# A change to a kernel

A Trainium2 kernel in raw Bass for eight cores. Each change is traced through the code before it is run; then its result is given, and at the end why.

## The inputs

The reference program's inputs, by name, type and shape, before any split over the cores:

~~~text
L0_attn_x: float32 [8, 2048, 1024]
L0_attn_Wq: float32 [1024, 1024]
L0_attn_Wk: float32 [1024, 1024]
L0_attn_Wv: float32 [1024, 1024]
L0_attn_Wo: float32 [1024, 1024]
L0_attn_gamma: float32 [1024]
L0_attn_beta: float32 [1024]
L0_attn_Wg1: float32 [1024, 64]
L0_attn_Wg2: float32 [64, 1024]
L0_ffn_W: float32 [1024, 1024]
L0_ffn_b: float32 [1024]
L0_ffn_lora_down: float32 [4, 100]
L0_ffn_lora_up: float32 [50, 4]
L0_ffn_down_aux: float32 [100, 1024]
L0_ffn_up_aux: float32 [1024, 50]
~~~

## The kernel

This version passes the check below.

~~~python
import numpy as np
import ml_dtypes
import concourse.bass as bass
import concourse.mybir as mybir
from concourse.bass_utils import run_bass_kernel_spmd
F32 = mybir.dt.float32
BF16 = mybir.dt.bfloat16
I32 = mybir.dt.int32
AF = mybir.ActivationFunctionType
ALU = mybir.AluOpType
T = 2048
E = 1024
H = 16
DH = 64
CH = 128
NCH = T // CH
NPAIR = H // 2
NTILE = T // 128
TB = 256
NB = T // TB
EPS = 1e-5
NRING = 6
WQ, WK, WV, WF, WO = range(5)
BF = np.dtype(ml_dtypes.bfloat16)
def A(ten, row0, col0, dims, rowcount=None):
    stride = ten.shape[1]
    if rowcount is None:
        rowcount = ten.shape[0] - row0
    return bass.AP(ten, row0 * stride + col0, [[stride, rowcount]] + list(dims))
def _build_slopes(n):
    def po2(m):
        start = 2.0 ** (-(2.0 ** (-(np.log2(m) - 3))))
        return [start * start ** i for i in range(m)]
    if np.log2(n).is_integer():
        return po2(n)
    closest = 2 ** int(np.floor(np.log2(n)))
    return po2(closest) + _build_slopes(2 * closest)[0::2][: n - closest]
def _consts():
    s = np.array(_build_slopes(H), dtype=np.float32)
    s = (s * np.float32(1.0 + 1e-5)).astype(np.float64)
    j = np.arange(CH, dtype=np.float64)
    diff = j[None, None, :] - j[None, :, None]
    m = np.where(diff >= 0, np.exp(-s[:, None, None] * diff), 0.0)
    maskt = np.zeros((CH, H * CH))
    for w in range(2):
        for r in range(2):
            for i in range(4):
                c0 = w * 1024 + r * 512 + i * 128
                maskt[:, c0:c0 + 128] = m[2 * (4 * w + i) + r]
    lamq = np.exp(-s[:, None] * (j + 1.0)[None, :])
    lamqb = np.zeros((128, NPAIR * CH))
    for p in range(NPAIR):
        lamqb[0:64, p * CH:(p + 1) * CH] = lamq[2 * p][None, :]
        lamqb[64:128, p * CH:(p + 1) * CH] = lamq[2 * p + 1][None, :]
    lamk = np.exp(-s[:, None] * (CH - 1.0 - j)[None, :])
    lamc = np.exp(-s * CH)
    lamcols = np.zeros((128, H + NPAIR))
    lamcols[:, 0:H] = lamk.T
    for p in range(NPAIR):
        lamcols[0:64, H + p] = lamc[2 * p]
        lamcols[64:128, H + p] = lamc[2 * p + 1]
    return dict(
        maskt=maskt.astype(BF), lamqb=lamqb.astype(BF),
        lamcols=lamcols.astype(BF).astype(np.float32), identb=np.eye(128, dtype=BF))
def block_steps(b, fill):
    g, h, t = 2 * b, 2 * b + 1, 2 * b + 4
    n = len(fill)
    at = {i: [] for i in range(-1, n)}
    at[-1] += [("t1", b + 1), ("s", g, 0)]
    if b <= 2:
        at[0] += [("nt", g - 1), ("s", g, 1), ("qkv", g), ("kt", g)]
        at[1] += [("y", g - 1)]
        at[3] += [("gd", b, 0), ("xst", t), ("xst", t + 1)]
        at[4] += [("gd", b, 1), ("xn", t), ("xn", t + 1)]
    else:
        at[-1] += [("gd", b, 0)]
        at[0] += [("s", g, 1), ("qkv", g), ("gd", b, 1), ("kt", g)]
    at[2] += [("sv", g), ("kvm", g), ("ost", g), ("kvd", g + 1)]
    at[5] += [("no", g)]
    at[6 if n > 12 else 7] += [("nt", g)]
    at[7] += [("s", h, 0)]
    if n > 12:
        at[8] += [("y", g)]
    if n == 20:
        at[9] += [("s", h, 1), ("qkv", h)]
        at[10] += [("kt", h)]
        at[11] += [("sv", h), ("kvm", h), ("ost", h), ("kvd", h + 1)]
        at[14] += [("no", h)]
        at[16] += [("nt", h)]
        at[18] += [("y", h)]
    elif n == 16:
        at[8] += [("s", h, 1), ("qkv", h), ("kt", h)]
        at[9] += [("sv", h), ("kvm", h), ("ost", h), ("kvd", h + 1)]
        at[11] += [("no", h)]
        at[13] += [("nt", h)]
        at[14] += [("y", h)]
    else:
        at[8] += [("y", g)]
        at[9] += [("kt", h), ("s", h, 1), ("qkv", h)]
        at[10] += [("sv", h), ("ost", h)]
        at[11] += [("kvm", h), ("kvd", h + 1)]
        at[11] += [("no", h)]
    if t < NTILE:
        at[(None, 6, 11, 4, 4, 4)[b]] += [("xt", t)]
        at[(None, 9, 13, 12, 12, 12)[b]] += [("xt", t + 1)]
    if b >= 2 and t + 2 < NTILE:
        at[12] += [("xst", t + 2)]
        at[13] += [("xst", t + 3), ("xn", t + 2)]
        at[14] += [("xn", t + 3)]
    at[{12: 5, 16: 9, 20: 9}[n]] += [("qh", g + 2)]
    at[{12: 10, 16: 11, 20: 13}[n]] += [("qh", h + 2)]
    s = list(at[-1])
    for i, u in enumerate(fill):
        s.append(u)
        s += at[i]
    return s
def four(kind, b):
    return [(kind, b, u) for u in range(4)]
def both(w):
    s = []
    for k in range(4):
        s += [("st", w, k, 1), ("st", w, k + 4, 0)]
    return s + [("st", w, k, 1) for k in range(4, 8)]
def make_steps():
    s = [("ld", WQ, 0), ("ld", WQ, 1), ("ld", WQ, 2), ("xst", 0), ("xst", 1), ("xn", 0), ("xt", 0),
         ("xn", 1), ("xt", 1), ("ld", WQ, 3), ("ld", WQ, 4), ("ld", WQ, 5), ("xst", 2), ("ld", WQ, 6),
         ("ld", WQ, 7), ("xst", 3), ("xn", 2), ("xn", 3)]
    s += [("ld", WK, k) for k in range(8)] + [("small",)] + [("ld", WF, k) for k in range(8)]
    s += [("st", WQ, 0, 0), ("st", WQ, 1, 0), ("xt", 2), ("st", WQ, 2, 0), ("xt", 3), ("st", WQ, 3, 0)]
    s += both(WQ) + [("lam",)]
    s += [("st", WK, k, 0) for k in range(4)] + both(WK) + [("half",)]
    s += [("ld", WV, 0), ("ld", WV, 1), ("ld", WV, 2), ("ld", WV, 3), ("ld", WV, 4), ("xst", 4), ("xst", 5), ("xn", 4), ("xn", 5)]
    s += [("ld", WV, k) for k in range(5, 8)]
    s += [("lp",), ("lu", 0), ("lu", 1), ("st", WF, 0, 0), ("t1", 0), ("st", WF, 1, 0), ("t1", 1),
          ("st", WF, 2, 0), ("st", WF, 3, 0)]
    s += both(WF)
    for k in range(8):
        s += [("st", WV, k, 0)]
        if k in (1, 2):
            s += [("xt", k + 3)]
        if k in (3, 4):
            s += [("gd", 0, k - 3)]
        if k >= 4:
            s += [("Q", 2, k - 4)]
    s += [("ld", WO, k) for k in range(6)] + [("qh", 0), ("kvd", 0), ("qh", 1), ("ld", WO, 6),
                                              ("ld", WO, 7)]
    s += [("s", 0, 0), ("V", 1, 0), ("s", 0, 1), ("qkv", 0), ("kt", 0), ("V", 1, 1),
          ("sv", 0), ("kvm", 0), ("ost", 0), ("kvd", 1), ("qh", 2), ("V", 1, 2), ("s", 1, 0), ("V", 1, 3),
          ("s", 1, 1), ("kt", 1), ("no", 0), ("K", 2, 0), ("nt", 0), ("K", 2, 1), ("qkv", 1), ("sv", 1),
          ("kvm", 1), ("ost", 1), ("kvd", 2), ("qh", 3), ("K", 2, 2), ("y", 0), ("K", 2, 3),
          ("no", 1)]
    s += block_steps(1, four("V", 2) + four("O", 0) + four("F", 2))
    for b in range(2, NB - 3):
        s += block_steps(b, four("Q", b + 1) + four("O", b - 1) + four("F", b + 1) + four("K", b + 1)
                         + four("V", b + 1))
    for b in range(NB - 3, NB - 1):
        s += block_steps(b, four("Q", b + 1) + four("O", b - 1) + four("K", b + 1) + four("V", b + 1))
    b = NB - 1
    g, h = 2 * b, 2 * b + 1
    s += [("s", g, 0), ("F", b - 1, 0), ("s", g, 1), ("qkv", g), ("kt", g), ("F", b - 1, 1),
          ("sv", g), ("ost", g), ("gd", b, 0), ("s", h, 0), ("F", b - 1, 2), ("F", b - 1, 3),
          ("s", h, 1), ("gd", b, 1), ("kvm", g), ("O", b - 1, 0), ("no", g), ("O", b - 1, 1),
          ("qkv", h), ("F", b, 0), ("sv", h), ("ost", h), ("F", b, 1), ("O", b - 1, 2), ("nt", g),
          ("O", b - 1, 3), ("y", g), ("no", h), ("F", b, 2), ("nt", h), ("F", b, 3), ("y", h),
          ("OL", 0, 0), ("OL", 0, 1)] + [("OM", v) for v in range(4)]
    return s
def build():
    nc = bass.Bass("TRN2", target_bir_lowering=False)
    dx = nc.dram_tensor("x", [T, E], F32, kind="ExternalInput").ap()
    dxt = nc.dram_tensor("xt", [NB * 128, 2048], F32, kind="ExternalInput").ap()
    dws = [nc.dram_tensor(n, [E, E], F32, kind="ExternalInput").ap()
           for n in ("wq", "wk", "wv", "wt", "wo")]
    dwg1 = nc.dram_tensor("wg1", [128, 512], F32, kind="ExternalInput").ap()
    dwg2 = nc.dram_tensor("wg2", [128, 512], F32, kind="ExternalInput").ap()
    dcol = nc.dram_tensor("cols", [128, 48], F32, kind="ExternalInput").ap()
    ddaux = nc.dram_tensor("daux", [100, E + 64], F32, kind="ExternalInput").ap()
    duaux = nc.dram_tensor("uauxt", [50, E + 128], F32, kind="ExternalInput").ap()
    dmaskt = nc.dram_tensor("maskt", [128, H * CH], BF16, kind="ExternalInput").ap()
    dlamqb = nc.dram_tensor("lamqb", [128, 1024], BF16, kind="ExternalInput").ap()
    didb = nc.dram_tensor("identb", [128, 128], BF16, kind="ExternalInput").ap()
    dy = nc.dram_tensor("y", [NB * 128, 2048], F32, kind="ExternalOutput").ap()
    cur = 16768
    off = {}
    def mk(name, shape, dt, at=None):
        nonlocal cur
        size = shape[1] * (2 if dt == BF16 else 4)
        if at is None:
            cur = (cur + 63) // 64 * 64
            at = cur
            cur += size
        off[name] = at
        return nc.alloc_sbuf_tensor_at(name, shape, dt, offset=at)
    WS = [mk(n, [128, 8192], BF16) for n in ("WQ", "WK", "WV", "WF", "WO")]
    WG1 = mk("WG1", [128, 1024], BF16)
    WG2 = mk("WG2", [128, 512], BF16)
    RING = [mk(f"RING{i}", [128, 1024], F32) for i in range(NRING)]
    XN = [mk(f"XN{i}", [128, 1024], BF16) for i in range(2)]
    XNT = [mk(f"XNT{i}", [128, 2048], BF16) for i in range(3)]
    QT = [mk(f"QT{i}", [128, 2048], BF16) for i in range(3)]
    KT = [mk(f"KT{i}", [128, 2048], BF16) for i in range(2)]
    VO = [mk(f"VO{i}", [128, 2048], BF16) for i in range(2)]
    G = [mk(f"G{i}", [128, 2048], BF16) for i in range(2)]
    TH = mk("TH", [128, 2048], F32)
    UN = mk("UN", [128, 1024], BF16)
    YT = mk("YT", [128, 2048], BF16)
    SAB = mk("SAB", [128, 2048], BF16)
    QH = [mk(f"QH{i}", [128, 1024], BF16) for i in range(2)]
    KTM = mk("KTM", [128, 1024], BF16)
    KVS = [mk(f"KVS{i}", [128, 512], BF16) for i in range(2)]
    KVD = mk("KVD", [128, 512], BF16)
    ON = mk("ON", [128, 1024], BF16)
    SG = [mk(f"SG{i}", [128, 512], F32) for i in range(2)]
    MASKT = mk("MASKT", [128, 2048], BF16)
    LAMQB = mk("LAMQB", [128, 1024], BF16)
    LAMKB = mk("LAMKB", [128, 1024], BF16)
    LAMCB = mk("LAMCB", [128, 512], BF16)
    IDB = mk("IDB", [128, 128], BF16)
    WARM = mk("WARM", [128, 1], BF16)
    TD = [mk(f"TD{i}", [128, 512], BF16) for i in range(2)]
    U4 = mk("U4", [128, 1024], BF16)
    COLS = mk("COLS", [128, 48], F32)
    HALF = mk("HALF", [128, 16], F32)
    BSX = [mk(f"BSX{i}", [128, 12], F32) for i in range(2)]
    BSO = [mk(f"BSO{i}", [128, 12], F32) for i in range(2)]
    MVX = [mk(f"MVX{i}", [128, 2], F32) for i in range(2)]
    RSX = [mk(f"RSX{i}", [128, 1], F32) for i in range(2)]
    MVO = [mk(f"MVO{i}", [128, 2], F32) for i in range(2)]
    RSO = [mk(f"RSO{i}", [128, 2], F32) for i in range(2)]
    VEX = [mk(f"VEX{i}", [128, 1], F32) for i in range(2)]
    VEO = [mk(f"VEO{i}", [128, 1], F32) for i in range(2)]
    EXPO = mk("EXPO", [128, 1], F32)
    assert cur <= 229344, f"sbuf over budget: {cur}"
    DAUXB = mk("DAUXB", [100, 1088], BF16, at=off["YT"])
    UAUXB = mk("UAUXB", [50, 1152], BF16, at=off["SAB"])
    PR = [nc.alloc_psum_tensor(f"pr{i}", [128, 512], F32) for i in range(4)]
    PS = nc.alloc_psum_tensor("ps", [128, 1024], F32)
    PO = nc.alloc_psum_tensor("po", [128, 1024], F32)
    ABANK = [PS[:, 0:512], PS[:, 512:1024], PO[:, 0:512], PO[:, 512:1024]]
    def sem(name):
        return nc.alloc_semaphore(name)
    s_ring = [sem(f"ring{i}_loaded") for i in range(NRING)]
    s_x0 = sem("first_half_loaded")
    s_out = [sem(f"ring{i}_stored") for i in range(NRING)]
    s_last = sem("last_stored")
    s_id = sem("ident_loaded")
    s_c = sem("small_loaded")
    s_cols = sem("cols_loaded")
    s_m = sem("mask_loaded")
    s_half = sem("halves_ready")
    s_lam = sem("decays_spread")
    s_bst = sem("bn_stats_done")
    s_expo = sem("exponent_set")
    s_xmv = sem("x_mean_var")
    s_xve = sem("x_var_eps")
    s_ove = sem("o_var_eps")
    s_xrs = sem("x_rstd")
    s_xn = sem("xn_ready")
    s_xt = sem("xn_transposed")
    s_kt = sem("k_transposed")
    s_nt = sem("o_transposed")
    s_xte = sem("xnt_stored")
    s_w = {(w, k): sem(f"w{w}_{k}_loaded") for w in range(5) for k in range(8)}
    s_kv0 = sem("kv_zeroed")
    s_u = sem("unit_summed")
    s_ua = sem("unit_stored_act")
    s_ud = sem("unit_stored_dve")
    s_qh = sem("qh_scaled")
    s_s = sem("scores_summed")
    s_mk = sem("scores_masked")
    s_ktm = sem("ktm_stored")
    s_o = sem("o_summed")
    s_kvm = sem("kv_summed")
    s_kvd = sem("kv_decayed")
    s_kv = sem("kv_ready")
    s_omv = sem("o_mean_var")
    s_ors = sem("o_rstd")
    s_onm = sem("o_neg_mean_rstd")
    s_no = sem("o_normed")
    s_un = sem("o_affine")
    s_y = sem("y_ready")
    s_res = sem("residual_added")
    s_fin = sem("last_residual_added")
    STEPS = make_steps()
    LOADS = [("x", t) for t in range(8)]
    for b in range(NB):
        LOADS += [("r", b, 0), ("r", b, 1)]
        if 2 * b + 9 < NTILE:
            LOADS += [("x", 2 * b + 8), ("x", 2 * b + 9)]
    RPOS = {e: n for n, e in enumerate(LOADS)}
    def loaded(e):
        return s_ring[RPOS[e] % NRING], 16 * (RPOS[e] // NRING + 1)
    def slot(e):
        return RING[RPOS[e] % NRING]
    TURNS = []
    for st in STEPS:
        if st[0] in ("Q", "K", "V", "F", "O", "OL", "OM", "lp", "lu", "t1", "xt", "kt", "nt", "kvm"):
            TURNS.append(st)
        elif st[0] == "gd":
            TURNS += [st + (0,), st + (1,)]
    TURN = {u: n for n, u in enumerate(TURNS)}
    OTHER = {"xt": s_xte, "kt": s_ktm, "nt": s_un, "kvm": s_kv}
    STREAM = {}
    for st in STEPS:
        if st[0] == "st" and st[2] == 7:
            STREAM[st] = [("st", "QKVF"[st[1]], st[3], u) for u in range(4)]
    SUM, EMPTIED = {}, {}
    na, nd, nu = 0, 0, 0
    for st in STEPS:
        for u in STREAM.get(st, [st + (0,), st + (1,)] if st[0] == "gd" else [st]):
            if u[0] in OTHER:
                EMPTIED[u] = (OTHER[u[0]], u[1] + 1 + (u == ("nt", NCH - 1)))
            elif u in TURN or st in STREAM:
                nu += 1
                SUM[u] = nu
                if u[0] in ("O", "OL", "OM"):
                    nd += 1
                    EMPTIED[u] = (s_ud, nd)
                else:
                    na += 1
                    EMPTIED[u] = (s_ua, na)
    BEFORE, held = {}, [None] * 4
    for st in STEPS:
        if st[0] == "st" and st[2] == 0 and st[3] == 1:
            for u in range(4):
                v = ("st", "QKVF"[st[1]], 1, u)
                BEFORE[v], held[u] = held[u], v
        for u in [st + (0,), st + (1,)] if st[0] == "gd" else [st]:
            if u in TURN:
                BEFORE[u], held[TURN[u] % 4] = held[TURN[u] % 4], u
    def bank(u):
        return PR[TURN[u] % 4]
    def bank16(u):
        return PR[TURN[u] % 4][:].bitcast(BF16)
    def summed(u):
        return s_u, SUM[u]
    def bank_free(u):
        return EMPTIED[BEFORE[u]]
    def stored(kind, b, u):
        return EMPTIED.get((kind, b, u)) or EMPTIED[("st", kind, b, u)]
    WLOADS = [(w, k) for w in (WQ, WK, WF, WV, WO) for k in range(8)]
    def stream_bank(w, b, u):
        return PR[u][:] if b else ABANK[u]
    def sp_program(sp):
        def store(b, h):
            sp.wait_ge(s_res, 4 * b + 2 * h + 2)
            n = RPOS[("r", b, h)]
            sp.dma_start(out=dy[b * 128:(b + 1) * 128, h * 1024:(h + 1) * 1024],
                         in_=RING[n % NRING][:]).then_inc(s_out[n % NRING], 16)
        nout = [0] * NRING
        for n, e in enumerate(LOADS):
            i = n % NRING
            if n >= NRING:
                old = LOADS[n - NRING]
                if old[0] == "x":
                    sp.wait_ge(s_xn, old[1] + 1)
                elif old[0] == "r":
                    store(old[1], old[2])
                    nout[i] += 1
                    sp.wait_ge(s_out[i], 16 * nout[i])
            if e[0] == "x":
                if e[1] in (4, 6):
                    sp.wait_ge(s_w[{4: (WF, 2), 6: (WV, 7)}[e[1]]], 16)
                src = dx[e[1] * 128:(e[1] + 1) * 128, :]
            else:
                if e == ("r", 0, 0):
                    sp.wait_ge(s_w[(WO, 3)], 16)
                src = dxt[e[1] * 128:(e[1] + 1) * 128, e[2] * 1024:(e[2] + 1) * 1024]
            if e == ("x", 0):
                sp.dma_start(out=RING[i][:, 0:512], in_=src[:, 0:512]).then_inc(s_x0, 16)
                sp.dma_start(out=RING[i][:, 512:1024], in_=src[:, 512:1024]).then_inc(s_ring[i], 16)
            else:
                sp.dma_start(out=RING[i][:], in_=src).then_inc(s_ring[i], 16)
            if e == ("x", 3):
                sp.dma_start(out=COLS[:], in_=dcol).then_inc(s_cols, 16)
            if e == ("x", 5):
                sp.wait_ge(s_w[(WV, 4)], 16)
                for dst, src in ((LAMQB, dlamqb), (MASKT, dmaskt)):
                    sp.dma_start(out=dst[:], in_=src).then_inc(s_m, 16)
        for e in LOADS[-NRING:]:
            if e[0] == "r" and e[1] < NB - 1:
                store(e[1], e[2])
                nout[RPOS[e] % NRING] += 1
        b = NB - 1
        for u in range(2):
            sp.wait_ge(s_res, 4 * b + u + 1)
            sp.dma_start(out=bass.AP(dy.tensor, b * 128 * 2048 + u * 1024, [[2048, 128], [256, 4], [1, 128]]),
                         in_=A(slot(("r", b, u)), 0, 0, [[256, 4], [1, 128]])).then_inc(s_last, 16)
        for v in range(4):
            sp.wait_ge(s_fin, v + 1)
            sp.dma_start(
                out=bass.AP(dy.tensor, b * 128 * 2048 + v * 512 + 128, [[2048, 128], [256, 2], [1, 128]]),
                in_=A(slot(("r", b, v // 2)), 0, v % 2 * 512 + 128, [[256, 2], [1, 128]])).then_inc(s_last, 16)
        for i in range(NRING):
            if nout[i]:
                sp.wait_ge(s_out[i], 16 * nout[i])
        sp.wait_ge(s_last, 6 * 16)
    def dve_program(dve):
        nst = 0
        def mean_var(lo, hi, bst, mv, hi_loaded=None):
            nonlocal nst
            dve.bn_stats(out=bst[:, 0:6], in_=lo)
            if hi_loaded:
                dve.wait_ge(*hi_loaded)
            dve.bn_stats(out=bst[:, 6:12], in_=hi).then_inc(s_bst, 1)
            nst += 1
            dve.wait_ge(s_bst, nst)
            return dve.bn_aggr(out=mv[:], in_=bst[:])
        for st in STEPS:
            kind = st[0]
            if kind == "xst":
                t = st[1]
                src = slot(("x", t))
                if t == 0:
                    dve.wait_ge(s_x0, 16)
                else:
                    dve.wait_ge(*loaded(("x", t)))
                if t >= 2:
                    dve.wait_ge(s_xmv, t - 1)
                    dve.wait_ge(s_xn, t - 1)
                mean_var(src[:, 0:512], src[:, 512:1024], BSX[t % 2], MVX[t % 2],
                         loaded(("x", t)) if t == 0 else None).then_inc(s_xmv, 1)
            elif kind == "xn":
                t = st[1]
                dve.wait_ge(s_xmv, t + 1)
                dve.wait_ge(s_xrs, t + 1)
                if t >= 2:
                    dve.wait_ge(s_xt, t - 1)
                dve.tensor_scalar(out=XN[t % 2][:], in0=slot(("x", t))[:],
                                  scalar1=MVX[t % 2][:, 0:1], scalar2=RSX[t % 2][:],
                                  op0=ALU.subtract, op1=ALU.mult).then_inc(s_xn, 1)
            elif kind == "ost":
                g = st[1]
                dve.wait_ge(s_o, g + 1)
                if g >= 2:
                    dve.wait_ge(s_omv, g - 1)
                    dve.wait_ge(s_onm, g - 1)
                mean_var(PO[:, 0:512], PO[:, 512:1024], BSO[g % 2], MVO[g % 2]).then_inc(s_omv, 1)
            elif kind == "half":
                dve.wait_ge(s_cols, 16)
                dve.tensor_scalar(out=HALF[:], in0=COLS[:, 8:24], scalar1=0.5, scalar2=None,
                                  op0=ALU.mult).then_inc(s_half, 1)
            elif kind == "s":
                g, w = st[1], st[2]
                if g == 0 and w == 0:
                    dve.wait_ge(s_m, 2 * 16)
                dve.wait_ge(s_s, 2 * g + w + 1)
                if g >= 1:
                    dve.wait_ge(s_o, g)
                dve.tensor_tensor(out=SAB[:, w * 1024:(w + 1) * 1024], in0=PS[:],
                                  in1=MASKT[:, w * 1024:(w + 1) * 1024],
                                  op=ALU.mult).then_inc(s_mk, 1)
            elif kind == "kt":
                g = st[1]
                dve.wait_ge(s_kt, g + 1)
                if g == 0:
                    dve.wait_ge(s_lam, 1)
                if g >= 1:
                    dve.wait_ge(s_kvm, g)
                dve.tensor_tensor(out=KTM[:], in0=bank16(st), in1=LAMKB[:],
                                  op=ALU.mult).then_inc(s_ktm, 1)
            elif kind == "kvm":
                g = st[1]
                dve.wait_ge(s_kvm, g + 1)
                dve.wait_ge(s_kvd, g + 1)
                dve.tensor_tensor(out=KVS[(g + 1) % 2][:], in0=KVD[:], in1=bank(st)[:],
                                  op=ALU.add).then_inc(s_kv, 1)
            elif kind == "y":
                g = st[1]
                b, c = g // 2, g % 2
                dve.wait_ge(s_un, g + 1)
                dve.wait_ge(*EMPTIED[("gd", b, 1, 1)])
                if b >= 1 and c == 0:
                    dve.wait_ge(*summed(("O", b - 1, 3)))
                for i in range(2 if g == NCH - 1 else 1):
                    n = 4 if g == NCH - 1 else 8
                    if i == 1:
                        dve.wait_ge(s_un, g + 2)
                    dve.scalar_tensor_tensor(
                        out=A(YT, 0, i * 1024 + c * 128, [[256, n], [1, 128]]),
                        in0=A(TH, 0, i * 1024 + c * 128, [[256, n], [1, 128]]), scalar=1.0,
                        in1=A(UN, 0, i * 512, [[128, n], [1, 128]]),
                        op0=ALU.add, op1=ALU.mult).then_inc(s_y, 1)
            elif kind == "O":
                b, u = st[1], st[2]
                n = 4 * b + u
                dve.wait_ge(*summed(st))
                dve.wait_ge(*stored("F", b, u))
                if n >= 2:
                    dve.wait_ge(s_res, n - 1)
                dve.tensor_tensor(out=SG[n % 2][:], in0=bank(st)[:],
                                  in1=G[b % 2][:, u * 512:(u + 1) * 512],
                                  op=ALU.mult).then_inc(s_ud, 1)
            elif kind == "OL":
                c, u = st[1], st[2]
                n = 4 * (NB - 1) + 2 * c + u
                dve.wait_ge(*summed(st))
                dve.wait_ge(*stored("F", NB - 1, 2 * u + 1))
                dve.wait_ge(s_res, n - 1)
                dve.tensor_tensor(out=SG[n % 2][:], in0=bank(st)[:],
                                  in1=A(G[(NB - 1) % 2], 0, u * 1024 + c * 128, [[256, 4], [1, 128]]),
                                  op=ALU.mult).then_inc(s_ud, 1)
            elif kind == "OM":
                v = st[1]
                e = ("r", NB - 1, v // 2)
                part = SG[v % 2][:, v // 2 * 256:v // 2 * 256 + 256]
                dve.wait_ge(*summed(st))
                dve.wait_ge(*stored("F", NB - 1, v))
                dve.wait_ge(s_res, 4 * (NB - 1) + 1 + v % 2)
                dve.tensor_tensor(out=part, in0=bank(st)[:, 0:256],
                                  in1=A(G[(NB - 1) % 2], 0, v * 512 + 128, [[256, 2], [1, 128]]),
                                  op=ALU.mult).then_inc(s_ud, 1)
                dve.wait_ge(*EMPTIED[st])
                dve.wait_ge(*loaded(e))
                acc = A(slot(e), 0, v % 2 * 512 + 128, [[256, 2], [1, 128]])
                dve.tensor_tensor(out=acc, in0=acc,
                                  in1=A(SG[v % 2], 0, v // 2 * 256, [[128, 2], [1, 128]]),
                                  op=ALU.add).then_inc(s_fin, 1)
    def act_program(act):
        act.dma_start(out=IDB[:], in_=didb).then_inc(s_id, 16)
        act.wait_ge(s_expo, 1)
        act.activation(out=WARM[:], in_=EXPO[:], func=AF.Silu)
        def ffn_out(b, u, psum, st):
            if b >= 2:
                act.wait_ge(*EMPTIED[("O", b - 2, u)])
            if b == 0 and u == 0:
                act.wait_ge(s_cols, 16)
            for i in range(2):
                oc = 2 * u + i
                ins = act.activation(out=G[b % 2][:, oc * 256:(oc + 1) * 256],
                                     in_=psum[:, i * 256:(i + 1) * 256],
                                     func=AF.Silu, bias=COLS[:, oc:oc + 1])
            ins.then_inc(s_ua, 1)
        for st in STEPS:
            kind = st[0]
            if kind == "xt":
                t = st[1]
                act.wait_ge(s_xt, t + 1)
                act.activation(out=A(XNT[t // 2 % 3], 0, t % 2 * 128, [[256, 8], [1, 128]]),
                               in_=bank16(st), func=AF.Copy).then_inc(s_xte, 1)
            elif kind == "st" and st[2] == 7:
                w, b = st[1], st[3]
                for u in range(4):
                    v = ("st", "QKVF"[w], b, u)
                    act.wait_ge(*summed(v))
                    if w == WF:
                        ffn_out(b, u, stream_bank(w, b, u), v)
                    else:
                        act.activation(out=(QT, KT, VO)[w][b][:, u * 512:(u + 1) * 512],
                                       in_=stream_bank(w, b, u), func=AF.Silu).then_inc(s_ua, 1)
            elif kind == "lam":
                act.wait_ge(s_cols, 16)
                for out, col, n in ((LAMKB, 24, 16), (LAMCB, 40, 8)):
                    act.activation(out=A(out, 0, 0, [[64, n], [1, 64]]),
                                   in_=A(COLS, 0, col, [[1, n], [0, 64]]),
                                   func=AF.Copy).then_inc(s_lam, 1)
            elif kind == "lp":
                act.wait_ge(s_c, 4 * 16)
                act.wait_ge(*summed(st))
                act.activation(out=A(WG1, 0, 64, [[128, 8], [1, 64]]),
                               in_=A(bank(st), 0, 0, [[64, 8], [1, 64]]),
                               func=AF.Copy).then_inc(s_ua, 1)
            elif kind == "lu":
                act.wait_ge(*summed(st))
                act.activation(out=U4[:, st[1] * 512:(st[1] + 1) * 512],
                               in_=bank(st)[:], func=AF.Copy).then_inc(s_ua, 1)
            elif kind == "t1":
                b = st[1]
                act.wait_ge(*summed(st))
                act.activation(out=TD[b % 2][:, 0:256], in_=bank(st)[:, 0:256], func=AF.Copy)
                for r in range(2):
                    ins = act.activation(out=TD[b % 2][64 - 64 * r:128 - 64 * r, 256:512],
                                         in_=bank(st)[64 * r:64 * r + 64, 0:256], func=AF.Copy)
                ins.then_inc(s_ua, 1)
            elif kind == "gd":
                b, d = st[1], st[2]
                if b >= 1 and d == 0:
                    act.wait_ge(s_y, 2 * b)
                for r in range(2):
                    act.wait_ge(*summed(st + (r,)))
                    act.activation(out=A(TH, 0, (4 * d + r) * 256, [[512, 2], [1, 256]]),
                                   in_=A(bank(st + (r,)), 0, 0, [[256, 2], [1, 256]]),
                                   func=AF.Tanh, scale=0.5).then_inc(s_ua, 1)
            elif kind in ("Q", "K"):
                b, u = st[1], st[2]
                act.wait_ge(*summed(st))
                if kind == "Q" and u == 0 and b >= 3:
                    act.wait_ge(s_qh, 2 * b - 4)
                dst = QT[b % 3] if kind == "Q" else KT[b % 2]
                act.activation(out=dst[:, u * 512:(u + 1) * 512],
                               in_=bank(st)[:], func=AF.Silu).then_inc(s_ua, 1)
            elif kind == "V":
                b, u = st[1], st[2]
                act.wait_ge(*summed(st))
                act.activation(out=VO[b % 2][:, u * 512:(u + 1) * 512],
                               in_=bank(st)[:], func=AF.Silu).then_inc(s_ua, 1)
            elif kind == "F":
                b, u = st[1], st[2]
                act.wait_ge(*summed(st))
                ffn_out(b, u, bank(st)[:], st)
            elif kind == "no":
                g = st[1]
                act.wait_ge(s_onm, g + 1)
                if g >= 1:
                    act.wait_ge(s_nt, g)
                act.activation(out=ON[:], in_=A(PO, 0, 0, [[64, 8], [512, 2], [1, 64]]),
                               func=AF.Identity, bias=RSO[g % 2][:, 1:2],
                               scale=RSO[g % 2][:, 0:1]).then_inc(s_no, 1)
            elif kind == "nt":
                g = st[1]
                act.wait_ge(s_nt, g + 1)
                if g == 0:
                    act.wait_ge(s_half, 1)
                if g >= 1:
                    act.wait_ge(s_y, g)
                for f in range(8):
                    ins = act.activation(out=UN[:, f * 128:(f + 1) * 128],
                                         in_=bank16(st)[:, f * 128:(f + 1) * 128],
                                         func=AF.Identity, bias=HALF[:, 8 + f:9 + f],
                                         scale=HALF[:, f:f + 1])
                    if g == NCH - 1 and f == 3:
                        ins.then_inc(s_un, 1)
                ins.then_inc(s_un, 1)
    def pe_program(pe):
        def transposes(st, src):
            for f in range(8):
                mm = pe.matmul(bank16(st)[:, f * 128:(f + 1) * 128], src(f), IDB[:],
                               start=(f == 0), stop=(f == 7), is_transpose=True)
            return mm
        def low_rank(b, u, bank0, bank1, last=False):
            for j in range(2):
                for r, out in ((0, bank0), (1, bank1)):
                    oc = 2 * (u + r) + j
                    mm = pe.matmul(out[:, j * 256:(j + 1) * 256],
                                   U4[64 * r:64 * r + 64, oc * 128:(oc + 1) * 128],
                                   TD[b % 2][64 * r:64 * r + 64, 256 - 256 * r:512 - 256 * r],
                                   start=(j == 0 and not last), stop=(j == 1 and last),
                                   tile_position=(64 * r, 0))
                    if j == 1 and last:
                        mm.then_inc(s_u, 1)
        for st in STEPS:
            kind = st[0]
            if kind == "xt":
                t = st[1]
                if t <= 1:
                    if t == 0:
                        pe.wait_ge(s_kv0, 1)
                    for i in range((130, 10)[t]):
                        pe.matmul(PO[:, 512:640], KVS[0][:, 0:128], KVS[0][:, 0:128], start=True, stop=True)
                    if t == 0:
                        pe.wait_ge(s_id, 16)
                if t >= 4:
                    pe.wait_ge(*bank_free(st))
                pe.wait_ge(s_xn, t + 1)
                transposes(st, lambda f: XN[t % 2][:, f * 128:(f + 1) * 128]).then_inc(s_xt, 1)
            elif kind == "kt":
                g = st[1]
                b, c = g // 2, g % 2
                pe.wait_ge(*bank_free(st))
                pe.wait_ge(*stored("K", b, 3))
                transposes(st, lambda f: KT[b % 2][:, f * 256 + c * 128:f * 256 + (c + 1) * 128]
                           ).then_inc(s_kt, 1)
            elif kind == "nt":
                g = st[1]
                pe.wait_ge(*bank_free(st))
                pe.wait_ge(s_no, g + 1)
                transposes(st, lambda f: ON[:, f * 128:(f + 1) * 128]).then_inc(s_nt, 1)
            elif kind == "st":
                w, k, b = st[1], st[2], st[3]
                pe.wait_ge(s_w[(w, k)], 16)
                if k == 0 and w == WQ:
                    if b == 0:
                        for i in range(14):
                            pe.matmul(PO[:, 512:640], KVS[0][:, 0:128], KVS[0][:, 0:128], start=True, stop=True)
                    pe.wait_ge(s_xte, 2 * b + 2)
                for u in range(4):
                    if k == 0 and b == 1:
                        pe.wait_ge(*bank_free(("st", "QKVF"[w], b, u)))
                    elif k == 0 and w != WQ:
                        pe.wait_ge(*EMPTIED[("st", {WK: "Q", WF: "K", WV: "F"}[w], 0, u)])
                    if w == WV:
                        c, n = u // 2, u % 2
                        mm = pe.matmul(stream_bank(w, b, u),
                                       XNT[b][:, k * 256 + c * 128:k * 256 + (c + 1) * 128],
                                       WS[w][:, k * 1024 + n * 512:k * 1024 + (n + 1) * 512],
                                       start=(k == 0), stop=(k == 7))
                    else:
                        for j in range(2):
                            oc = 2 * u + j
                            mm = pe.matmul(stream_bank(w, b, u)[:, j * 256:(j + 1) * 256],
                                           WS[w][:, k * 1024 + oc * 128:k * 1024 + (oc + 1) * 128],
                                           XNT[b][:, k * 256:(k + 1) * 256],
                                           start=(k == 0 and j == 0),
                                           stop=(k == 7 and j == 1 and w != WF))
                    if k == 7 and w != WF:
                        mm.then_inc(s_u, 1)
                    elif k == 7 and u % 2 == 1:
                        if u == 1:
                            pe.wait_ge(*EMPTIED[("lu", 1)])
                            pe.wait_ge(*EMPTIED[("t1", b)])
                        low_rank(b, u - 1, stream_bank(w, b, u - 1), stream_bank(w, b, u), last=True)
            elif kind == "lp":
                pe.wait_ge(*bank_free(st))
                pe.wait_ge(s_c, 4 * 16)
                for k in range(8):
                    mm = pe.matmul(bank(st)[:, k * 64:(k + 1) * 64],
                                   DAUXB[:, k * 128:(k + 1) * 128], DAUXB[:, E:E + 64],
                                   start=(k == 0), stop=(k == 7))
                mm.then_inc(s_u, 1)
            elif kind == "lu":
                h = st[1]
                pe.wait_ge(*bank_free(st))
                pe.matmul(bank(st)[:], UAUXB[:, E:E + 128], UAUXB[:, h * 512:(h + 1) * 512],
                          start=True, stop=True).then_inc(s_u, 1)
            elif kind == "t1":
                b = st[1]
                pe.wait_ge(*bank_free(st))
                pe.wait_ge(s_xte, 2 * b + 2)
                if b == 0:
                    pe.wait_ge(*EMPTIED[("lp",)])
                for k in range(8):
                    mm = pe.matmul(bank(st)[:, 0:256], WG1[:, k * 128:(k + 1) * 128],
                                   XNT[b % 3][:, k * 256:(k + 1) * 256],
                                   start=(k == 0), stop=(k == 7))
                mm.then_inc(s_u, 1)
            elif kind == "gd":
                b, d = st[1], st[2]
                u0, u1 = st + (0,), st + (1,)
                pe.wait_ge(*bank_free(u0))
                pe.wait_ge(*bank_free(u1))
                pe.wait_ge(*EMPTIED[("t1", b)])
                for i in range(2):
                    m0 = pe.matmul(bank(u0)[:, i * 256:(i + 1) * 256],
                                   WG2[0:64, (2 * d + i) * 128:(2 * d + i + 1) * 128], TD[b % 2][0:64, 0:256],
                                   start=(i == 0), stop=(i == 1), tile_position=(0, 0))
                    m1 = pe.matmul(bank(u1)[:, i * 256:(i + 1) * 256],
                                   WG2[64:128, (2 * d + i) * 128:(2 * d + i + 1) * 128],
                                   TD[b % 2][64:128, 256:512],
                                   start=(i == 0), stop=(i == 1), tile_position=(64, 0))
                m0.then_inc(s_u, 1)
                m1.then_inc(s_u, 1)
            elif kind in ("Q", "K", "F", "O"):
                b, u = st[1], st[2]
                w = {"Q": WQ, "K": WK, "F": WF, "O": WO}[kind]
                src = YT if kind == "O" else XNT[b % 3]
                pe.wait_ge(*bank_free(st))
                if kind == "F" and u % 2 == 0:
                    if u == 0:
                        pe.wait_ge(*EMPTIED[("t1", b)])
                    pe.wait_ge(*bank_free((kind, b, u + 1)))
                    low_rank(b, u, bank(st), bank((kind, b, u + 1)))
                if kind == "O" and b == 0 and u == 0:
                    for k in range(8):
                        pe.wait_ge(s_w[(WO, k)], 16)
                if kind == "O" and u == 0:
                    pe.wait_ge(s_y, 2 * b + 2)
                if kind == "Q" and u == 0:
                    pe.wait_ge(s_xte, 2 * b + 2)
                for j in range(2):
                    oc = 2 * u + j
                    for k in range(8):
                        mm = pe.matmul(bank(st)[:, j * 256:(j + 1) * 256],
                                       WS[w][:, k * 1024 + oc * 128:k * 1024 + (oc + 1) * 128],
                                       src[:, k * 256:(k + 1) * 256],
                                       start=(j == 0 and k == 0 and kind != "F"),
                                       stop=(j == 1 and k == 7))
                mm.then_inc(s_u, 1)
            elif kind == "V":
                b, u = st[1], st[2]
                c, n = u // 2, u % 2
                pe.wait_ge(*bank_free(st))
                for k in range(8):
                    mm = pe.matmul(bank(st)[:],
                                   XNT[b % 3][:, k * 256 + c * 128:k * 256 + (c + 1) * 128],
                                   WS[WV][:, k * 1024 + n * 512:k * 1024 + (n + 1) * 512],
                                   start=(k == 0), stop=(k == 7))
                mm.then_inc(s_u, 1)
            elif kind in ("OL", "OM"):
                c = 0 if kind == "OL" else 1
                ocs = range(4 * st[2], 4 * st[2] + 4) if c == 0 else range(2 * st[1], 2 * st[1] + 2)
                pe.wait_ge(*bank_free(st))
                for k in range(8):
                    if k % 4 == 0:
                        pe.wait_ge(s_y, 2 * (NB - 1) + c + 1 + c * (k // 4))
                    for j, oc in enumerate(ocs):
                        mm = pe.matmul(bank(st)[:, j * 128:(j + 1) * 128],
                                       WS[WO][:, k * 1024 + oc * 128:k * 1024 + (oc + 1) * 128],
                                       YT[:, k * 256 + c * 128:k * 256 + (c + 1) * 128],
                                       start=(j == 0 and k == 0), stop=(oc == ocs[-1] and k == 7))
                mm.then_inc(s_u, 1)
            elif kind == "s":
                g, w = st[1], st[2]
                b, c = g // 2, g % 2
                pe.wait_ge(*stored("Q", b, 2 * w + 1))
                pe.wait_ge(*stored("K", b, 2 * w + 1))
                if g == 0 and w == 0:
                    pe.wait_ge(*EMPTIED[("st", "V", 0, 1)])
                else:
                    pe.wait_ge(s_mk, 2 * g + w)
                for i in range(4):
                    col = (4 * w + i) * 256 + c * 128
                    for r in range(2):
                        mm = pe.matmul(PS[:, r * 512 + i * 128:r * 512 + (i + 1) * 128],
                                       KT[b % 2][r * 64:(r + 1) * 64, col:col + 128],
                                       QT[b % 3][r * 64:(r + 1) * 64, col:col + 128],
                                       start=(i == 0), stop=(i == 3), tile_position=(64 * r, 0))
                mm.then_inc(s_s, 1)
            elif kind == "qkv":
                g = st[1]
                pe.wait_ge(s_qh, g + 1)
                if g == 0:
                    pe.wait_ge(s_kv0, 1)
                    pe.wait_ge(*EMPTIED[("st", "V", 0, 3)])
                else:
                    pe.wait_ge(s_kv, g)
                    pe.wait_ge(s_no, g)
                for p in range(8):
                    for r in range(2):
                        pe.matmul(PO[:, r * 512 + p * 64:r * 512 + (p + 1) * 64],
                                  QH[g % 2][r * 64:(r + 1) * 64, p * 128:(p + 1) * 128],
                                  KVS[g % 2][r * 64:(r + 1) * 64, p * 64:(p + 1) * 64],
                                  start=(p == 0), stop=False, tile_position=(64 * r, 0))
            elif kind == "sv":
                g = st[1]
                b, c = g // 2, g % 2
                pe.wait_ge(s_mk, 2 * g + 2)
                pe.wait_ge(*stored("V", b, 2 * c + 1))
                for p in range(8):
                    for r in range(2):
                        col = (p // 4) * 1024 + r * 512 + (p % 4) * 128
                        mm = pe.matmul(PO[:, r * 512 + p * 64:r * 512 + (p + 1) * 64],
                                       SAB[:, col:col + 128],
                                       VO[b % 2][:, c * 1024 + (2 * p + r) * 64:
                                                 c * 1024 + (2 * p + r + 1) * 64],
                                       start=False, stop=(p == 7))
                mm.then_inc(s_o, 1)
            elif kind == "kvm":
                g = st[1]
                b, c = g // 2, g % 2
                pe.wait_ge(*bank_free(st))
                pe.wait_ge(s_ktm, g + 1)
                for p in range(8):
                    for r in range(2):
                        h = 2 * p + r
                        mm = pe.matmul(bank(st)[r * 64:(r + 1) * 64, p * 64:(p + 1) * 64],
                                       KTM[:, h * 64:(h + 1) * 64],
                                       VO[b % 2][:, c * 1024 + h * 64:c * 1024 + (h + 1) * 64],
                                       start=(p == 0), stop=(p == 7), tile_position=(0, 64 * r))
                mm.then_inc(s_kvm, 1)
    def pool_program(pool):
        pool.memset(KVS[0][:], 0.0).then_inc(s_kv0, 1)
        pool.memset(EXPO[:], -0.5).then_inc(s_expo, 1)
        pool.wait_ge(s_expo, 1)
        for st in STEPS:
            kind = st[0]
            if kind == "ld":
                w, k = st[1], st[2]
                n = WLOADS.index((w, k))
                if n >= 6:
                    pool.wait_ge(s_w[WLOADS[n - 6]], 16)
                pool.dma_start(out=WS[w][:, k * 1024:(k + 1) * 1024],
                               in_=dws[w][k * 128:(k + 1) * 128, :]).then_inc(s_w[(w, k)], 16)
            elif kind == "small":
                pool.dma_start(out=DAUXB[:], in_=ddaux).then_inc(s_c, 16)
                pool.dma_start(out=UAUXB[:], in_=duaux).then_inc(s_c, 16)
                pool.dma_start(out=WG2[:], in_=dwg2).then_inc(s_c, 16)
                pool.dma_start(out=A(WG1, 0, 0, [[128, 8], [1, 64]]),
                               in_=bass.AP(dwg1.tensor, 0, [[512, 128], [64, 8], [1, 64]])
                               ).then_inc(s_c, 16)
            elif kind == "xst":
                t = st[1]
                pool.wait_ge(s_xmv, t + 1)
                if t >= 2:
                    pool.wait_ge(s_xn, t - 1)
                pool.tensor_scalar(out=VEX[t % 2][:], in0=MVX[t % 2][:, 1:2], scalar1=EPS,
                                   scalar2=None, op0=ALU.add).then_inc(s_xve, 1)
                pool.wait_ge(s_xve, t + 1)
                pool.tensor_tensor(out=RSX[t % 2][:], in0=VEX[t % 2][:], in1=EXPO[:],
                                   op=ALU.pow).then_inc(s_xrs, 1)
            elif kind == "ost":
                g = st[1]
                pool.wait_ge(s_omv, g + 1)
                if g >= 2:
                    pool.wait_ge(s_no, g - 1)
                pool.tensor_scalar(out=VEO[g % 2][:], in0=MVO[g % 2][:, 1:2], scalar1=EPS,
                                   scalar2=None, op0=ALU.add).then_inc(s_ove, 1)
                pool.wait_ge(s_ove, g + 1)
                pool.tensor_tensor(out=RSO[g % 2][:, 0:1], in0=VEO[g % 2][:], in1=EXPO[:],
                                   op=ALU.pow).then_inc(s_ors, 1)
                pool.wait_ge(s_ors, g + 1)
                pool.tensor_scalar(out=RSO[g % 2][:, 1:2], in0=MVO[g % 2][:, 0:1],
                                   scalar1=RSO[g % 2][:, 0:1], scalar2=-1.0,
                                   op0=ALU.mult, op1=ALU.mult).then_inc(s_onm, 1)
            elif kind == "qh" and st[1] < NCH:
                g = st[1]
                b, c = g // 2, g % 2
                pool.wait_ge(*stored("Q", b, 3))
                if g == 0:
                    pool.wait_ge(s_m, 2 * 16)
                if g >= 2:
                    pool.wait_ge(s_o, g - 1)
                pool.tensor_tensor(out=A(QH[g % 2], 0, 0, [[128, 8], [1, 128]]),
                                   in0=A(QT[b % 3], 0, c * 128, [[256, 8], [1, 128]]),
                                   in1=A(LAMQB, 0, 0, [[128, 8], [1, 128]]),
                                   op=ALU.mult).then_inc(s_qh, 1)
            elif kind == "kvd" and st[1] < NCH - 1:
                g = st[1]
                if g == 0:
                    pool.wait_ge(s_kv0, 1)
                    pool.wait_ge(s_lam, 2)
                else:
                    pool.wait_ge(s_kv, g)
                pool.tensor_tensor(out=KVD[:], in0=KVS[g % 2][:], in1=LAMCB[:],
                                   op=ALU.mult).then_inc(s_kvd, 1)
            elif kind == "O":
                b, u = st[1], st[2]
                n = 4 * b + u
                e = ("r", b, u // 2)
                pool.wait_ge(*EMPTIED[st])
                pool.wait_ge(*loaded(e))
                acc = slot(e)[:, (u % 2) * 512:(u % 2 + 1) * 512]
                pool.tensor_tensor(out=acc, in0=acc, in1=SG[n % 2][:],
                                   op=ALU.add).then_inc(s_res, 1)
            elif kind == "OL":
                c, u = st[1], st[2]
                n = 4 * (NB - 1) + 2 * c + u
                e = ("r", NB - 1, u)
                pool.wait_ge(*EMPTIED[st])
                pool.wait_ge(*loaded(e))
                acc = A(slot(e), 0, c * 128, [[256, 4], [1, 128]])
                pool.tensor_tensor(out=acc, in0=acc, in1=A(SG[n % 2], 0, 0, [[128, 4], [1, 128]]),
                                   op=ALU.add).then_inc(s_res, 1)
    with nc.Block() as block:
        block.sync(sp_program)
        block.gpsimd(pool_program)
        block.vector(dve_program)
        block.scalar(act_program)
        block.tensor(pe_program)
    return nc
_NC_CACHE = {}
def kernel(L0_attn_x, L0_attn_Wq, L0_attn_Wk, L0_attn_Wv, L0_attn_Wo,
           L0_attn_gamma, L0_attn_beta, L0_attn_Wg1, L0_attn_Wg2,
           L0_ffn_W, L0_ffn_b, L0_ffn_lora_down, L0_ffn_lora_up,
           L0_ffn_down_aux, L0_ffn_up_aux):
    if "nc" not in _NC_CACHE:
        _NC_CACHE["nc"] = build()
    nc = _NC_CACHE["nc"]
    cst = _consts()
    f32 = np.float32
    def cont(a):
        return np.ascontiguousarray(a, dtype=f32)
    def beside(aux, factor, times):
        z = np.zeros((aux.shape[0], 60), dtype=f32)
        return cont(np.concatenate([aux] + [factor, z] * times, axis=1))
    wg1 = np.asarray(L0_attn_Wg1, dtype=f32).reshape(8, 128, DH)
    wg2 = np.asarray(L0_attn_Wg2, dtype=f32).reshape(DH, 4, 2, 128)
    cols = np.concatenate([np.asarray(v, dtype=f32).reshape(8, 128).T
                           for v in (L0_ffn_b, L0_attn_gamma, L0_attn_beta)] + [cst["lamcols"]], axis=1)
    shared = {
        "wq": cont(L0_attn_Wq), "wk": cont(L0_attn_Wk), "wv": cont(L0_attn_Wv),
        "wt": cont(np.asarray(L0_ffn_W, dtype=f32).T), "wo": cont(L0_attn_Wo),
        "wg1": cont(wg1.transpose(1, 0, 2).reshape(128, 512)),
        "wg2": cont(wg2.transpose(2, 0, 1, 3).reshape(128, 512)),
        "cols": cont(cols),
        "daux": beside(np.asarray(L0_ffn_down_aux, dtype=f32), np.asarray(L0_ffn_lora_down, dtype=f32).T, 1),
        "uauxt": beside(np.asarray(L0_ffn_up_aux, dtype=f32).T, np.asarray(L0_ffn_lora_up, dtype=f32), 2),
        "maskt": cst["maskt"], "lamqb": cst["lamqb"], "identb": cst["identb"],
    }
    xs = np.ascontiguousarray(np.asarray(L0_attn_x, dtype=f32))
    xt = np.ascontiguousarray(
        xs.reshape(8, NB, TB, 8, 128).transpose(0, 1, 4, 3, 2).reshape(8, NB * 128, 2048))
    in_maps = [dict(shared, x=xs[b], xt=xt[b]) for b in range(8)]
    res = run_bass_kernel_spmd(nc, in_maps, core_ids=list(range(8)))
    out = np.stack([np.asarray(res.results[b]["y"], dtype=f32) for b in range(8)])
    out = out.reshape(8, NB, 128, 8, TB).transpose(0, 1, 4, 3, 2).reshape(8, T, E)
    return np.ascontiguousarray(out)
~~~

## The check

Each version is built for the chip and then run in the instruction-level simulator with its race detector on. The run must end, and the outputs must be finite and agree with the reference within bounds. A version can fail by a data race, a semaphore race, a deadlock, NaN or inf, wrong values, a read of memory that it has not written, or a refusal by the build. The simulator fills memory that was never written with NaN and refuses most reads of bytes that still belong to an earlier tile.

## Change 1, to the kernel above

~~~diff
--- before.py
+++ after.py
@@ -160,8 +160,8 @@
     s += [("s", g, 0), ("F", b - 1, 0), ("s", g, 1), ("qkv", g), ("kt", g), ("F", b - 1, 1),
           ("sv", g), ("ost", g), ("gd", b, 0), ("s", h, 0), ("F", b - 1, 2), ("F", b - 1, 3),
           ("s", h, 1), ("gd", b, 1), ("kvm", g), ("O", b - 1, 0), ("no", g), ("O", b - 1, 1),
-          ("qkv", h), ("F", b, 0), ("sv", h), ("ost", h), ("F", b, 1), ("O", b - 1, 2), ("nt", g),
-          ("O", b - 1, 3), ("y", g), ("no", h), ("F", b, 2), ("nt", h), ("F", b, 3), ("y", h),
+          ("qkv", h), ("F", b, 0), ("sv", h), ("ost", h), ("O", b - 1, 2), ("nt", g),
+          ("O", b - 1, 3), ("y", g), ("F", b, 1), ("no", h), ("F", b, 2), ("F", b, 3), ("nt", h), ("y", h),
           ("OL", 0, 0), ("OL", 0, 1)] + [("OM", v) for v in range(4)]
     return s
 def build():
@@ -239,7 +239,7 @@
     def sem(name):
         return nc.alloc_semaphore(name)
     s_ring = [sem(f"ring{i}_loaded") for i in range(NRING)]
-    s_x0 = sem("first_half_loaded")
+    s_half_x = [sem("first_half_of_x%d_loaded" % t) for t in range(2)]
     s_out = [sem(f"ring{i}_stored") for i in range(NRING)]
     s_last = sem("last_stored")
     s_id = sem("ident_loaded")
@@ -346,6 +346,7 @@
             n = RPOS[("r", b, h)]
             sp.dma_start(out=dy[b * 128:(b + 1) * 128, h * 1024:(h + 1) * 1024],
                          in_=RING[n % NRING][:]).then_inc(s_out[n % NRING], 16)
+        sp.dma_start(out=IDB[:], in_=didb).then_inc(s_id, 16)
         nout = [0] * NRING
         for n, e in enumerate(LOADS):
             i = n % NRING
@@ -365,8 +366,8 @@
                 if e == ("r", 0, 0):
                     sp.wait_ge(s_w[(WO, 3)], 16)
                 src = dxt[e[1] * 128:(e[1] + 1) * 128, e[2] * 1024:(e[2] + 1) * 1024]
-            if e == ("x", 0):
-                sp.dma_start(out=RING[i][:, 0:512], in_=src[:, 0:512]).then_inc(s_x0, 16)
+            if e in (("x", 0), ("x", 1)):
+                sp.dma_start(out=RING[i][:, 0:512], in_=src[:, 0:512]).then_inc(s_half_x[e[1]], 16)
                 sp.dma_start(out=RING[i][:, 512:1024], in_=src[:, 512:1024]).then_inc(s_ring[i], 16)
             else:
                 sp.dma_start(out=RING[i][:], in_=src).then_inc(s_ring[i], 16)
@@ -410,15 +411,15 @@
             if kind == "xst":
                 t = st[1]
                 src = slot(("x", t))
-                if t == 0:
-                    dve.wait_ge(s_x0, 16)
+                if t <= 1:
+                    dve.wait_ge(s_half_x[t], 16)
                 else:
                     dve.wait_ge(*loaded(("x", t)))
                 if t >= 2:
                     dve.wait_ge(s_xmv, t - 1)
                     dve.wait_ge(s_xn, t - 1)
                 mean_var(src[:, 0:512], src[:, 512:1024], BSX[t % 2], MVX[t % 2],
-                         loaded(("x", t)) if t == 0 else None).then_inc(s_xmv, 1)
+                         loaded(("x", t)) if t <= 1 else None).then_inc(s_xmv, 1)
             elif kind == "xn":
                 t = st[1]
                 dve.wait_ge(s_xmv, t + 1)
@@ -516,7 +517,6 @@
                                   in1=A(SG[v % 2], 0, v // 2 * 256, [[128, 2], [1, 128]]),
                                   op=ALU.add).then_inc(s_fin, 1)
     def act_program(act):
-        act.dma_start(out=IDB[:], in_=didb).then_inc(s_id, 16)
         act.wait_ge(s_expo, 1)
         act.activation(out=WARM[:], in_=EXPO[:], func=AF.Silu)
         def ffn_out(b, u, psum, st):
@@ -855,6 +855,8 @@
             if kind == "ld":
                 w, k = st[1], st[2]
                 n = WLOADS.index((w, k))
+                if n == 0:
+                    pool.wait_ge(s_id, 16)
                 if n >= 6:
                     pool.wait_ge(s_w[WLOADS[n - 6]], 16)
                 pool.dma_start(out=WS[w][:, k * 1024:(k + 1) * 1024],
~~~

### Trace

1. The hunks in order.
 - `make_steps`, last block (b = 7, g = 14, h = 15): `("F", b, 1)` moves from before `("O", b - 1, 2)` to after `("y", g)`, and `("nt", h)` moves behind `("F", b, 3)`. This alters the TURNS numbering, the PR bank (turn % 4), BEFORE and SUM.
 - `s_x0` becomes the list `s_half_x` of two semaphores.
 - SP: the IDB load is put first, incrementing `s_id`.
 - SP: x tile 1 (ring slot 1) is loaded in halves, like tile 0.
 - DVE: `xst` for t <= 1 waits on `s_half_x[t]`, then on `loaded` before the second half.
 - ACT: its IDB load goes away.
 - Pool: the first weight load (n = 0) waits `s_id >= 16`.

2. Split load of x tile 1: does every reader of the second half still wait for it? SP issues columns 0:512 with `s_half_x[1]` += 16 and columns 512:1024 with `s_ring[1]` += 16. `loaded(("x", 1))` is `(s_ring[1], 16)`, since RPOS 1 // 6 = 0. DVE waits `s_half_x[1] >= 16`, runs `bn_stats` on 0:512, then waits `s_ring[1] >= 16` through `hi_loaded`, then runs `bn_stats` on 512:1024. Each semaphore has one DMA in flight, so 16 means all of that half has landed; the Trainium skill states that only the full 16 shows this.

3. Is `xn` 1 covered for both halves? It reads the whole slot on the same DVE queue after both waits were passed, and also waits `s_xmv >= 2`, whose second increment follows the second `bn_stats`. Ring slot 1 is next loaded with n = 7, ("x", 7): SP first waits `s_xn >= 2`, and `s_ring[1]` then goes to 32, matching `16 * (7 // 6 + 1)`. Counts hold.

4. Name `s_x0`: its uses were the SP load and the DVE wait, and both are rewritten. One more semaphore is allocated; the listed ones number roughly a hundred (40 of them weights), below the 256 that the Trainium skill gives per core.

5. IDB moved to SP: who reads IDB, and what does it wait on? PE's `transposes` read it, first at `xt` 0, after `pe.wait_ge(s_id, 16)`. `s_id` gets exactly one += 16, now from SP. Pool's added wait at n = 0 (WQ, 0) needs only that first SP DMA, which has no wait before it, so no cycle starts there. Before it Pool has done both memsets, so `s_kv0` and `s_expo` are already issued. ACT now begins with its `s_expo` wait, which Pool meets.

6. Now the reordered tail. TURNS takes the kinds Q, K, V, F, O, OL, OM, lp, lu, t1, xt, kt, nt, kvm and gd halves; qkv, sv, ost, no, y and s take no turn. Let n be the turn of `("F", 7, 0)`.
 - Old order: F(7,0) n, F(7,1) n+1, O(6,2) n+2, nt 14 n+3, O(6,3) n+4, F(7,2) n+5, nt 15 n+6, F(7,3) n+7.
 - New order: F(7,0) n, O(6,2) n+1, nt 14 n+2, O(6,3) n+3, F(7,1) n+4, F(7,2) n+5, F(7,3) n+6, nt 15 n+7, OL(0,0) n+8.
 So F(7,1) now falls exactly four turns after F(7,0), in the same PR bank (n % 4).

7. Does the PE touch the bank of F(7,1) before F(7,1)'s own turn? Yes. For `kind == "F" and u % 2 == 0` the PE runs `pe.wait_ge(*bank_free((kind, b, u + 1)))` and then `low_rank(b, u, bank(st), bank((kind, b, u + 1)))`. At step F(7,0) this asks for `bank_free(("F", 7, 1))`, that is `EMPTIED[BEFORE[("F", 7, 1)]]`.

8. What is BEFORE there? The loop sets `BEFORE[u], held[TURN[u] % 4] = held[TURN[u] % 4], u`. F(7,0) puts itself into held[n % 4]; O(6,2), nt 14 and O(6,3) go to the other three entries; F(7,1) at n+4 finds F(7,0). So BEFORE[F(7,1)] is F(7,0), and the wait is for EMPTIED[F(7,0)] = (s_ua, N), where N counts ACT's own evacuation of F(7,0).

9. Can s_ua reach N before the PE passes? ACT reaches step F(7,0) and does `act.wait_ge(*summed(st))`, with s_u needing SUM[F(7,0)]. The only increment giving that value is `mm.then_inc(s_u, 1)` at the end of the PE's own F(7,0) step, after the blocked wait. `low_rank` with `last=False` increments nothing, and in any case comes after the wait. The PE's earlier steps bring s_u only to SUM - 1, since SUM follows STEPS order. ACT's program is in order, so no later unit raises s_ua past N - 1 either. `ffn_out` increments s_ua only after that wait. Hence PE waits for ACT and ACT waits for PE.

10. Does some other engine break the cycle? DVE increments s_ud and Pool s_res; neither touches s_u or s_ua. DVE stops at `ost` 15, which needs s_o from `sv` 15, behind the blocked PE step. SP then waits on s_res for the last stores. Nothing frees it.

11. Other F pairs: block_steps keeps `four("F", ...)` as fill, where other turns can separate a pair, but those lines are untouched and so give the same turns as in the passing version. F(6,0) and F(6,1) in the tail are separated only by kt 14 (s and qkv take no turn), a distance of two, also unchanged. F(7,2) and F(7,3) are now adjacent, distance 1: `bank_free` of F(7,2) is O(6,2) and of F(7,3) is nt 14, both earlier units. The moved nt 15 at n+7 follows O(6,3) in its bank and waits for that. Those would be fine if reached.

12. Would anything fail sooner? The start-up changes of steps 2 to 5 are ordered by full-count waits, and blocks 1 to 6 keep their order. The reordering gives no earlier hazard: the PE stops before writing the shared bank, so no overwritten partial sum is reached. The wait cycle depends on no timing: PE at F(7,0) needs s_ua to reach N, and ACT needs the s_u that PE would give only afterwards. The forecast is a hang near the end of the last block.

Verdict before the run: it deadlocks (chance of passing: 2 in 100).

### Result

The version deadlocked.

~~~text
DeadlockException: Deadlock detected!
simulate(): machine quiescent with 5 timeline(s) still parked — deadlock:
  Core 0: PE waits for ACT, ACT waits for PE.
  Core 0: PE is stuck at I-6470 (EventSemaphore, just before kernel.py:633): unit_stored_act (Sem174) is 167 and must be >= 168. ACT I-1981 (Activation, kernel.py:529) would add 1, but comes 3 instructions after I-1978, where ACT is stuck; 3 more instructions would add to it.
  Core 0: ACT is stuck at I-1978 (EventSemaphore, just before kernel.py:529): unit_summed (Sem173) is 193 and must be >= 194. PE I-6490 (Matmult, kernel.py:761) would add 1, but comes 20 instructions after I-6470, where PE is stuck; 11 more instructions would add to it.
  Core 0: PL is stuck at I-652 (EventSemaphore, just before kernel.py:886): o_mean_var (Sem184) is 15 and must be >= 16. DVE I-1289 (BNStatsAggregate, kernel.py:408) would add 1, but comes 6 instructions after I-1283, where DVE is stuck.
  Core 0: SP is stuck at I-210 (EventSemaphore, just before kernel.py:347): residual_added (Sem190) is 26 and must be >= 28. PL I-661 (TensorTensor, kernel.py:923) would add 1, but comes 9 instructions after I-652, where PL is stuck; 3 more instructions would add to it.
  Core 0: DVE is stuck at I-1283 (EventSemaphore, just before kernel.py:402): o_summed (Sem180) is 15 and must be >= 16. PE I-6508 (Matmult, kernel.py:830) would add 1, but comes 38 instructions after I-6470, where PE is stuck.
~~~

## Trying a fix

Steps 7 to 9 found it: PE lacks unit_stored_act 168 (has 167), ACT lacks unit_summed 194 (has 193). The moved `("F", b, 1)` set it off. Putting `("O", b - 1, 2)` before `("F", b, 0)` makes the distance three, keeping `("F", b, 1)` behind `("y", g)`.

~~~diff
--- before.py
+++ after.py
@@ -161,5 +161,5 @@
           ("sv", g), ("ost", g), ("gd", b, 0), ("s", h, 0), ("F", b - 1, 2), ("F", b - 1, 3),
           ("s", h, 1), ("gd", b, 1), ("kvm", g), ("O", b - 1, 0), ("no", g), ("O", b - 1, 1),
-          ("qkv", h), ("F", b, 0), ("sv", h), ("ost", h), ("O", b - 1, 2), ("nt", g),
+          ("qkv", h), ("O", b - 1, 2), ("F", b, 0), ("sv", h), ("ost", h), ("nt", g),
           ("O", b - 1, 3), ("y", g), ("F", b, 1), ("no", h), ("F", b, 2), ("F", b, 3), ("nt", h), ("y", h),
           ("OL", 0, 0), ("OL", 0, 1)] + [("OM", v) for v in range(4)]
~~~

The early low-rank write for F(7,1) now waits for O(6,2), which DVE empties before `ost` 15 and without `sv` 15. Only nt 14 and O(6,3) follow F(7,0) before F(7,1), in other banks, so the partial sum stays intact. New risk: F(7,0) now waits on kvm 14 and O(6,2), both earlier on DVE. The later banks all wait on earlier units; a fault hidden in the start-up remains possible but unlikely. Chance of passing: 93 in 100.

The patched version passed the check.

The pass confirms that the cycle is gone. F(7,1) stays behind `("y", g)`, and the reordered tail and the start-up hunks pass together, though none was tested alone; the patched version was not run on a chip. The patch cures the fault. It gives up the change's place for O(6,2): F(7,0) and sv 15 now follow it on the PE. Moving `("F", b, 1)` ahead of `("O", b - 1, 3)` would also make the distance three.

## Why change 1 failed

The deciding rule comes from the PE's `F` branch, which waits for `bank_free((kind, b, u + 1))` at the even unit, together with `bank(u)` being `PR[TURN[u] % 4]`: the odd unit must lie fewer than four turns after its even partner. Before the change it lay one turn after.

A chip would hang too (not run): the Trainium skill's "Debugging Trainium Hangs" lists unsatisfiable semaphore waits as a cause.

The trace in hindsight. Steps 6 to 9 decided it, and they hold: distance four, `BEFORE` naming F(7,0), and the wait of each engine for the other. Step 10's stop of DVE at `ost` 15 also shows in the message. The patched version keeps the split load of x tile 1, the IDB load on SP and the added Pool wait, so the orders of steps 2 to 5 held under the check. It also keeps `("nt", h)` behind `("F", b, 3)`; O(6,3) is still the earlier unit in the bank of nt 15, as in step 11.

To carry over. When a schedule that numbers bank turns is reordered, recompute each unit's predecessor in its bank, and check every place where a step waits in advance for a later unit's bank: here an F pair four turns apart made the PE wait for its own unfinished unit.
